# A change to a kernel

A Trainium2 kernel in raw Bass. Each change is traced through the code before it is run; then its result is given, and at the end why.

## The inputs

From the reference program:

~~~python
kernel_name = 'mk_rec_standalone_d1_rec_r8_2b2dd8'
_drawn_inputs = setup_inputs
def setup_inputs(seed: int=0):
    np.random.seed(seed)
    _w = jnp.asarray
    def _rec_inputs():
        import jax
        import jax.numpy as jnp
        _rk = jax.random.key(seed)
        r_features = jax.random.uniform(jax.random.fold_in(_rk, 1), (1024, 2, 5128), jnp.float32, 0.0, 1)
        r_stm = 0.00782532 + 1.00527 * jax.random.normal(jax.random.fold_in(_rk, 2), (1024, 2, 1), jnp.float32)
        return (r_features, r_stm)
    r_features, r_stm = _rec_inputs()
    def _L0_rec_setup():
        import jax, jax.numpy as jnp
        import numpy as np
        B, P, NUM_FEATURES, M = (512, 2, 5128, 512)
        key = jax.random.key(seed)
        ks = jax.random.split(key, 8)
        return {'features': jax.random.uniform(ks[0], (B, P, NUM_FEATURES), dtype=jnp.float32), 'stm': jax.random.normal(ks[1], (B, P, 1), dtype=jnp.float32), 'W_ft': jax.random.normal(ks[2], (M, NUM_FEATURES), dtype=jnp.float32) * 0.01, 'b_ft': jax.random.normal(ks[3], (M,), dtype=jnp.float32) * 0.01, 'W1': jax.random.normal(ks[4], (32, 2 * M), dtype=jnp.float32) * 0.05, 'b1': jax.random.normal(ks[5], (32,), dtype=jnp.float32) * 0.05, 'W2': jax.random.normal(ks[6], (1, 32), dtype=jnp.float32) * 0.1, 'b2': jax.random.normal(ks[7], (1,), dtype=jnp.float32) * 0.1}
    _L0_rec_all = _L0_rec_setup()
    _L0_rec_in = {k: v for k, v in _L0_rec_all.items() if k in ('W_ft', 'b_ft', 'W1', 'b1', 'W2', 'b2')}
    del _L0_rec_all
    return {'r_features': r_features, 'r_stm': r_stm, 'L0_rec_W_ft': _L0_rec_in['W_ft'], 'L0_rec_b_ft': _L0_rec_in['b_ft'], 'L0_rec_W1': _L0_rec_in['W1'], 'L0_rec_b1': _L0_rec_in['b1'], 'L0_rec_W2': _L0_rec_in['W2'], 'L0_rec_b2': _L0_rec_in['b2']}
def setup_inputs(seed=0):
    import zlib
    import numpy as np
    out = dict(_drawn_inputs(seed))
    spreads = {}
    factors = {'L0_rec_b_ft': 2.797}
    for name, (base, spread) in spreads.items():
        noise = np.random.default_rng([zlib.crc32(name.encode()), seed]).standard_normal(out[name].shape)
        drawn = base * np.exp(spread * noise) if base else spread * noise
        out[name] = jnp.asarray(drawn.astype(out[name].dtype))
    for name, factor in factors.items():
        out[name] = (out[name] * factor).astype(out[name].dtype)
    return out
~~~

## The kernel

This version passes the check below.

~~~python
from contextlib import ExitStack
import concourse.bass as bass
from concourse import mybir
F32 = mybir.dt.float32
F32R = mybir.dt.float32r
ALU = mybir.AluOpType
ACT = mybir.ActivationFunctionType
P = 128
BANK = 512
WARM_UP = 22
K_PAIRS = 20
COLS = 1024
MH = 256
PASSES = 3
STEPS = PASSES * K_PAIRS + K_PAIRS // 2
STAGED = 4
OPEN = 12
RAW = 6
RAW_HOME = 4
HI = 3
OPEN_HALVES = ((0, 0), (1, 0), (2, 0), (0, 1), (3, 0), (1, 1), (2, 1), (3, 1)) + tuple(
    (g, pos) for g in range(STAGED, OPEN) for pos in range(2))
TURN = 2 * K_PAIRS
LATE_S2 = STAGED
HALVES = (((0, 0, 0), (1, 1, 4)), ((1, 1, 0), (0, 0, 4)), ((1, 0, 0), (0, 1, 4)), ((0, 0, 0), (1, 1, 0)))
def pass_of(g):
    f = min(g // K_PAIRS, PASSES)
    return f, g - f * K_PAIRS
def feature_net(nc, x_p, w_p, x_rest, w_rest, stm, b_ft, w1_t, b1, w2_t, b2, out):
    L1 = w1_t.shape[2]
    Q = P // L1
    QB = BANK // Q
    M = 2 * MH
    UT = M // P
    PERSP = COLS // BANK
    KT1 = PERSP * UT
    R = 8
    ctx = ExitStack()
    with ctx:
        base = (nc.sbuf_base + 63) // 64 * 64
        place = [base]
        def sb(name, shape, dt=F32, at=None):
            nbytes = 4
            for n in shape[1:]:
                nbytes *= n
            offset = place[0] if at is None else at
            if at is None:
                place[0] += (nbytes + 63) // 64 * 64
            return nc.alloc_sbuf_tensor_at(name, shape, dt, offset=offset)
        def sem(name):
            return ctx.enter_context(nc.semaphore(name))
        CST = 2 * RAW_HOME
        TST = CST + 4
        KEPT = 2 * RAW
        OUT = TST + 8
        xs_at = place[0]
        xs = sb("xs", [P, TST + K_PAIRS, COLS])
        x_lo = [sb("x_lo_home", [P, CST, COLS], F32R, at=xs_at),
                sb("x_lo_early", [P, 4, COLS], F32R, at=xs_at + 4 * CST * COLS),
                sb("x_lo_late", [P, 4, COLS], F32R, at=xs_at + 4 * TST * COLS)]
        ws_at = place[0]
        ws = sb("ws", [P, KEPT + K_PAIRS, MH])
        w_lo = sb("w_lo", [P, RAW, 2, MH], F32R, at=ws_at)
        x_hi = sb("x_hi", [P, HI, 2, COLS], F32R)
        w_hi = sb("w_hi", [P, HI, 2, MH], F32R)
        c_at = place[0]
        c_early = sb("c_early", [P, 2, 2 * COLS])
        c_late = sb("c_late", [P, 2, 2 * COLS], at=xs_at + 4 * CST * COLS)
        c_all = [c_early[:, 0, :], c_early[:, 1, :], c_late[:, 0, :], c_late[:, 1, :]]
        open_x = sb("open_x", [P, STAGED, COLS], at=c_at)
        xr_raw = sb("xr_raw", [P, 2, COLS], at=c_at)
        wr_raw = sb("wr_raw", [P, 3, MH], at=c_at + 8 * COLS)
        xr_low = sb("xr_low", [P, 2, COLS], F32R, at=c_at)
        wr_low = sb("wr_low", [P, 3, MH], F32R, at=c_at + 8 * COLS)
        xr_at = place[0]
        xr = sb("xr", [P, 2, COLS], F32R)
        open_w = sb("open_w", [P, STAGED, MH], at=xr_at)
        wr = sb("wr", [P, 3, MH], F32R)
        stm_at = xs_at + 4 * (TST + 4) * COLS
        stm_all = sb("stm_all", [P, 2, COLS], at=stm_at)
        part = sb("part", [P, 2, BANK], at=stm_at + 8 * COLS)
        hid = sb("hid", [P, 2, QB], at=stm_at + 12 * COLS)
        res = sb("res", [Q, 2, QB], at=stm_at + 13 * COLS)
        b_ft_col = sb("b_ft_col", [P, UT])
        w1_sb = sb("w1_sb", [P, KT1, L1])
        b1_col = sb("b1_col", [P, 1])
        add_up = sb("add_up", [P, L1])
        w2_diag = sb("w2_diag", [P, Q])
        b2_col = sb("b2_col", [Q, 1])
        idle = sb("idle", [P, BANK // 2], mybir.dt.bfloat16)
        sums = ctx.enter_context(nc.psum_tensor("sums", [P, 8, BANK], F32))
        x_loaded = [sem(f"x_loaded{j}") for j in range(RAW)]
        w_loaded = [sem(f"w_loaded{j}") for j in range(RAW)]
        t_loaded = [sem(f"t_loaded{j}") for j in range(RAW)]
        s_loaded = [sem(f"s_loaded{j}") for j in range(RAW)]
        open_w_loaded = [sem(f"open_w_loaded{j}") for j in range(STAGED)]
        open_x_loaded = [sem(f"open_x_loaded{j}") for j in range(STAGED + 1)]
        open_hi = sem("open_hi")
        open_lo = sem("open_lo")
        a_done = sem("a_done")
        x_sum = sem("x_sum")
        w_sum = sem("w_sum")
        s_kept = sem("s_kept")
        x_hi_ready = sem("x_hi_ready")
        w_hi_ready = sem("w_hi_ready")
        x_lo_ready = sem("x_lo_ready")
        w_lo_ready = sem("w_lo_ready")
        step_done = sem("step_done")
        bank_full = sem("bank_full")
        drained = sem("drained")
        seeded = sem("seeded")
        idle_zeroed = sem("idle_zeroed")
        rest_loaded = sem("rest_loaded")
        rest_hi = sem("rest_hi")
        rest_signed = sem("rest_signed")
        rest_low = sem("rest_low")
        rest_ready = sem("rest_ready")
        const_zeroed = sem("const_zeroed")
        add_up_built = sem("add_up_built")
        b_loaded = sem("b_loaded")
        head_loaded = sem("head_loaded")
        stm_loaded = sem("stm_loaded")
        c_sum = sem("c_sum")
        act_ready = sem("act_ready")
        last_sum = sem("last_sum")
        l1_full = sem("l1_full")
        part_ready = sem("part_ready")
        l1_summed = sem("l1_summed")
        hid_ready = sem("hid_ready")
        l2_full = sem("l2_full")
        res_ready = sem("res_ready")
        stored = sem("stored")
        REST_DMAS = P // (2 * R) + Q
        HEAD_DMAS = 2 + 2 * Q
        def slot(g):
            return g % RAW if g < TURN else (g - TURN) % RAW
        def raw_x(g):
            n = slot(g)
            if n < RAW_HOME:
                return 2 * n
            return (CST if g < TURN else TST) + 2 * (n - RAW_HOME)
        def raw_w(g):
            return 2 * slot(g)
        def x_pair(g):
            f, k = pass_of(g)
            i = raw_x(g)
            j = TST + k if f < 2 else i + 1
            return xs[:, i:j + 1:j - i, :]
        def low_x(g):
            n = slot(g)
            if n < RAW_HOME:
                return x_lo[0][:, 2 * n:2 * n + 2, :]
            n = 2 * (n - RAW_HOME)
            return x_lo[1 if g < TURN else 2][:, n:n + 2, :]
        def w_pair(g):
            f, k = pass_of(g)
            i = raw_w(g)
            j = KEPT + k if f == 1 else i + 1
            return ws[:, i:j + 1:j - i, :]
        def loads_x(g):
            f, _ = pass_of(g)
            return 0 if g < STAGED else 2 if f == PASSES else 1
        def loads_w(g):
            f, _ = pass_of(g)
            return 2 if f == PASSES else 1
        def x_count(g):
            return 16 * sum(loads_x(i) for i in range(g + 1) if slot(i) == slot(g))
        def w_count(g):
            return 16 * sum(loads_w(i) for i in range(g + 1) if slot(i) == slot(g))
        def t_count(k):
            return 16 * (k // RAW + 1)
        def later(g):
            return g - OPEN + 1
        def pieces(g, pos):
            if (g, pos) == (0, 0) or (g < STAGED and pos == 1):
                return (0, BANK), (BANK, COLS)
            return ((0, COLS),)
        def halves_before(n):
            return sum(1 + len(pieces(*half)) for half in OPEN_HALVES[:n])
        def x_sums(g):
            return g + 1 + min(g + 1, STAGED)
        def kept_count(g):
            f, k = pass_of(g)
            if f == 0:
                return max(g + 1 - LATE_S2, 0)
            return K_PAIRS - LATE_S2 + k + 1 if f == 1 and k < LATE_S2 else K_PAIRS
        block = ctx.enter_context(nc.Block())
        @block.sync
        def _(sp):
            sp.dma_start(open_x[:, 0, 0:BANK], x_p[0, :, 0, 0:BANK]).then_inc(open_x_loaded[0], 16)
            sp.dma_start(open_x[:, 0, BANK:COLS], x_p[0, :, 0, BANK:COLS]).then_inc(open_x_loaded[STAGED], 16)
            for g, pos in OPEN_HALVES[1:2 * STAGED]:
                if pos == 0:
                    if g > 1:
                        sp.dma_start(open_w[:, g, :], w_p[g, :, 0, :]).then_inc(open_w_loaded[g], 16)
                    sp.dma_start(open_x[:, g, :], x_p[g, :, 0, :]).then_inc(open_x_loaded[g], 16)
                else:
                    sp.dma_start(ws[:, raw_w(g) + 1, :], w_p[g, :, 1, :]).then_inc(w_loaded[g], 16)
                    sp.dma_start(ws[:, KEPT + g, :], w_p[g, :, 2, :]).then_inc(s_loaded[g], 16)
                    sp.dma_start(xs[:, TST + g, :], x_p[g, :, 1, :]).then_inc(t_loaded[g], 16)
            for g in range(STAGED, STEPS):
                f, k = pass_of(g)
                if g in (TURN + RAW_HOME, TURN + RAW_HOME + 1):
                    sp.wait_ge(x_sum, x_sums(TURN + 2 * (g - TURN - RAW_HOME) + 1))
                elif TURN <= g < TURN + RAW_HOME:
                    sp.wait_ge(step_done, g - RAW_HOME + 1)
                elif g >= RAW:
                    sp.wait_ge(step_done, g - RAW + 1)
                i, j, n = raw_w(g), raw_x(g), slot(g)
                if f == 0:
                    sp.dma_start(ws[:, i:i + 2, :], w_p[k, :, 0:2, :]).then_inc(w_loaded[n], 16)
                    sp.dma_start(ws[:, KEPT + k, :], w_p[k, :, 2, :]).then_inc(s_loaded[n], 16)
                    sp.dma_start(xs[:, j, :], x_p[k, :, 0, :]).then_inc(x_loaded[n], 16)
                    sp.dma_start(xs[:, TST + k, :], x_p[k, :, 1, :]).then_inc(t_loaded[n], 16)
                elif f == 1:
                    sp.dma_start(ws[:, i:i + 2, :], w_p[k, :, 0:2, :]).then_inc(w_loaded[n], 16)
                    sp.dma_start(xs[:, j:j + 2, :], x_p[k, :, 1:3, :]).then_inc(x_loaded[n], 16)
                elif f == 2:
                    sp.dma_start(ws[:, i:i + 2, :], w_p[k, :, 2:4, :]).then_inc(w_loaded[n], 16)
                    sp.dma_start(xs[:, j:j + 2, :], x_p[k, :, 2:4, :]).then_inc(x_loaded[n], 16)
                else:
                    for pos in range(2):
                        sp.dma_start(ws[:, i + pos, :], w_p[2 * k + pos, :, 3, :]).then_inc(w_loaded[n], 16)
                        sp.dma_start(xs[:, j + pos, :], x_p[2 * k + pos, :, 3, :]).then_inc(x_loaded[n], 16)
                if g == TURN + 10:
                    sp.wait_ge(x_sum, x_sums(TURN + 5))
                    sp.dma_start(stm_all[:, :, :].rearrange("p h n -> p (h n)"),
                                 stm.rearrange("(a n) -> a n", a=1).broadcast_to([P, 2 * COLS]))\
                        .then_inc(stm_loaded, 16)
            for n, h in enumerate((1, 0)):
                sp.wait_ge(res_ready, n + 1)
                sp.dma_start(out.rearrange("(h q n) -> h q n", h=2, q=Q)[h], res[:, h, :]).then_inc(stored, 16)
            sp.wait_ge(stored, 32)
        @block.gpsimd
        def _(pool):
            pool.memset(add_up[:, :], 0.0).then_inc(add_up_built, 1)
            pool.memset(b1_col[:, :], 0.0).then_inc(const_zeroed, 1)
            pool.memset(w2_diag[:, :], 0.0).then_inc(const_zeroed, 1)
            for g in range(P // L1):
                pool.wait_ge(add_up_built, g + 1)
                pool.affine_select(out=add_up[:, :], in_=add_up[:, :], compare_op=ALU.not_equal, fill=1.0,
                                   base=-L1 * g, pattern=[[-1, L1]], channel_multiplier=1)\
                    .then_inc(add_up_built, 1)
            pool.wait_ge(step_done, 9)
            pool.dma_start(b_ft_col[:, :], b_ft).then_inc(b_loaded, 16)
            pool.dma_start(xr_raw[:, :, :], x_rest).then_inc(rest_loaded, 16)
            pool.dma_start(wr_raw[:, 0:2, :], w_rest).then_inc(rest_loaded, 16)
            pool.dma_start(w1_sb[:, :, :], w1_t).then_inc(head_loaded, 16)
            pool.wait_ge(const_zeroed, 2)
            pool.dma_start(b1_col[0:L1, :], b1).then_inc(head_loaded, 16)
            for q in range(Q):
                pool.dma_start(w2_diag[q * L1:(q + 1) * L1, q:q + 1], w2_t).then_inc(head_loaded, 16)
                pool.dma_start(b2_col[q:q + 1, :], b2).then_inc(head_loaded, 16)
            pool.wait_ge(rest_low, 1)
            for q in range(R, P, 2 * R):
                pool.dma_start(xr[q:q + R, :, :].bitcast(F32), xr_low[q:q + R, :, :].bitcast(F32))\
                    .then_inc(rest_ready, 16)
            pool.wait_ge(rest_low, 2)
            for q in range(2 * R, P, 4 * R):
                pool.dma_start(wr[q:q + 2 * R, :, :].bitcast(F32), wr_low[q:q + 2 * R, :, :].bitcast(F32))\
                    .then_inc(rest_ready, 16)
        @block.scalar
        def _(sc):
            def open_half(n, g, pos):
                if g >= HI:
                    sc.wait_ge(step_done if pos else a_done, g - HI + 1)
                if pos == 0 and g < STAGED:
                    sc.wait_ge(open_w_loaded[g], 16)
                    nc.scalar.activation(w_hi[:, g % HI, 0, :], open_w[:, g, :], ACT.Copy).then_inc(open_hi, 1)
                    sc.wait_ge(open_x_loaded[g], 16)
                    for i, (a, b) in enumerate(pieces(g, 0)):
                        if i:
                            sc.wait_ge(open_x_loaded[STAGED], 16)
                        nc.scalar.activation(x_hi[:, g % HI, 0, a:b], open_x[:, g, a:b], ACT.Copy).then_inc(open_hi, 1)
                elif pos == 0:
                    sc.wait_ge(w_loaded[slot(g)], w_count(g))
                    nc.scalar.activation(w_hi[:, g % HI, 0, :], ws[:, raw_w(g), :], ACT.Copy).then_inc(open_hi, 1)
                    sc.wait_ge(x_loaded[slot(g)], x_count(g))
                    nc.scalar.activation(x_hi[:, g % HI, 0, :], xs[:, raw_x(g), :], ACT.Copy).then_inc(open_hi, 1)
                else:
                    sc.wait_ge(w_sum, g + 1)
                    nc.scalar.activation(w_hi[:, g % HI, 1, :], ws[:, raw_w(g) + 1, :], ACT.Copy)\
                        .then_inc(open_hi, 1)
                    parts = pieces(g, 1)
                    for i, (a, b) in enumerate(parts):
                        sc.wait_ge(x_sum, x_sums(g) - len(parts) + i + 1)
                        nc.scalar.activation(x_hi[:, g % HI, 1, a:b], xs[:, TST + g, a:b], ACT.Copy)\
                            .then_inc(open_hi, 1)
            def round_step(g):
                f, k = pass_of(g)
                sc.wait_ge(step_done, g - HI + 1)
                if f < PASSES:
                    sc.wait_ge(w_sum, g + 1)
                    if f == 1 and k < LATE_S2:
                        sc.wait_ge(s_kept, kept_count(g))
                else:
                    sc.wait_ge(w_loaded[slot(g)], w_count(g))
                nc.scalar.activation(w_hi[:, g % HI, :, :], w_pair(g), ACT.Copy).then_inc(w_hi_ready, 1)
                if f < PASSES:
                    sc.wait_ge(x_sum, x_sums(g))
                else:
                    sc.wait_ge(x_loaded[slot(g)], x_count(g))
                nc.scalar.activation(x_hi[:, g % HI, :, :], x_pair(g), ACT.Copy).then_inc(x_hi_ready, 1)
            def seed(b):
                sc.wait_ge(drained, 16 + b + 1)
                nc.scalar.activation(sums[:, b, :], c_all[0][:, b * BANK:(b + 1) * BANK], ACT.Identity,
                                     bias=b_ft_col[:, b // 2:b // 2 + 1]).then_inc(seeded, 1)
            def drain(f):
                for b in range(8):
                    if b < 7:
                        sc.wait_ge(bank_full, 7 * f + b + 1)
                    else:
                        sc.wait_ge(step_done, K_PAIRS * (f + 1))
                    half, n = divmod(b, 4)
                    src = sums[:, b, :]
                    cols = slice(n * BANK, (n + 1) * BANK)
                    if f == 0:
                        nc.scalar.activation(c_all[half][:, cols], src, ACT.Copy).then_inc(drained, 1)
                    elif f == 1:
                        bias = b_ft_col[:, 2 + n // 2:3 + n // 2]
                        if half == 0:
                            nc.scalar.activation(c_all[2][:, cols], src, ACT.Copy).then_inc(drained, 1)
                        else:
                            nc.scalar.activation(c_all[3][:, cols], src, ACT.Identity, bias=bias)\
                                .then_inc(drained, 1)
                    else:
                        m = 2 * half + n // 2
                        to = xs[:, OUT + 2 * half + n // 2, (n % 2) * BANK:(n % 2 + 1) * BANK]
                        nc.scalar.activation(to, src, ACT.Identity, bias=b_ft_col[:, m:m + 1])\
                            .then_inc(drained, 1)
                        if 1 <= b <= 4:
                            seed(b - 1)
            for g in range(2):
                sc.dma_start(open_w[:, g, :], w_p[g, :, 0, :]).then_inc(open_w_loaded[g], 16)
            for n, (g, pos) in enumerate(OPEN_HALVES):
                open_half(n, g, pos)
            for g in range(OPEN, STEPS):
                if g == 15:
                    sc.wait_ge(rest_loaded, 16 * 2)
                    nc.scalar.activation(xr[:, :, :], xr_raw[:, :, :], ACT.Copy).then_inc(rest_hi, 1)
                    sc.wait_ge(rest_signed, 1)
                    nc.scalar.activation(wr[:, :, :], wr_raw[:, :, :], ACT.Copy).then_inc(rest_hi, 1)
                if g == K_PAIRS + 2:
                    sc.wait_ge(rest_ready, 16 * REST_DMAS)
                    drain(0)
                if g == TURN + 2:
                    sc.wait_ge(b_loaded, 16)
                    drain(1)
                if g == 3 * K_PAIRS + 2:
                    drain(2)
                round_step(g)
            sc.wait_ge(head_loaded, 16 * HEAD_DMAS)
            for n, h in enumerate((1, 0)):
                sc.wait_ge(l1_full, n + 1)
                nc.scalar.activation(part[:, h, :], sums[:, 4 + n, :], ACT.Identity,
                                     bias=b1_col[:, 0:1]).then_inc(part_ready, 1)
        @block.vector
        def _(dve):
            def open_low(n, g, pos):
                before = halves_before(n)
                if pos == 0 and g < STAGED:
                    w_src, x_src = open_w[:, g, :], open_x[:, g, :]
                elif pos == 0:
                    w_src, x_src = ws[:, raw_w(g), :], xs[:, raw_x(g), :]
                else:
                    w_src, x_src = ws[:, raw_w(g) + 1, :], xs[:, TST + g, :]
                dve.wait_ge(open_hi, before + 1)
                nc.vector.tensor_tensor(w_lo[:, slot(g), pos, :], w_src, w_hi[:, g % HI, pos, :].bitcast(F32),
                                        ALU.subtract).then_inc(open_lo, 1)
                for i, (a, b) in enumerate(pieces(g, pos)):
                    dve.wait_ge(open_hi, before + 2 + i)
                    nc.vector.tensor_tensor(low_x(g)[:, pos, a:b], x_src[:, a:b],
                                            x_hi[:, g % HI, pos, a:b].bitcast(F32), ALU.subtract)\
                        .then_inc(open_lo, 1)
            def sums_of(g):
                f, k = pass_of(g)
                i, j, n = raw_w(g), raw_x(g), slot(g)
                staged = g < STAGED
                dve.wait_ge(w_loaded[n], w_count(g))
                if f == 0:
                    if staged:
                        dve.wait_ge(open_w_loaded[g], 16)
                    dve.wait_ge(s_loaded[n], t_count(k))
                    nc.vector.tensor_tensor(ws[:, i + 1, :], ws[:, i + 1, :], ws[:, KEPT + k, :], ALU.add)\
                        .then_inc(w_sum, 1)
                    dve.wait_ge(t_loaded[n], t_count(k))
                    if staged:
                        dve.wait_ge(open_x_loaded[g], 16)
                        if g == 0:
                            dve.wait_ge(open_x_loaded[STAGED], 16)
                    else:
                        dve.wait_ge(x_loaded[n], x_count(g))
                    b11 = open_x[:, g, :] if staged else xs[:, j, :]
                    for a, b in pieces(g, 1):
                        nc.vector.tensor_tensor(xs[:, TST + k, a:b], xs[:, TST + k, a:b], b11[:, a:b],
                                                ALU.subtract).then_inc(x_sum, 1)
                    if k >= LATE_S2:
                        dve.wait_ge(w_sum, g + 1)
                        nc.vector.tensor_tensor(ws[:, KEPT + k, :], ws[:, i + 1, :], ws[:, i, :], ALU.subtract)\
                            .then_inc(s_kept, 1)
                elif f == 1:
                    nc.vector.tensor_tensor(ws[:, i, :], ws[:, i, :], ws[:, i + 1, :], ALU.subtract)\
                        .then_inc(w_sum, 1)
                    if k < LATE_S2:
                        dve.wait_ge(w_sum, g + 1)
                        nc.vector.tensor_tensor(ws[:, KEPT + k, :], ws[:, KEPT + k, :], ws[:, i, :], ALU.subtract)\
                            .then_inc(s_kept, 1)
                    dve.wait_ge(x_loaded[n], x_count(g))
                    nc.vector.tensor_tensor(x_pair(g), xs[:, j + 1:j + 2, :].broadcast_to([P, 2, COLS]),
                                            x_pair(g), ALU.subtract).then_inc(x_sum, 1)
                elif f == 2:
                    dve.wait_ge(s_kept, K_PAIRS)
                    nc.vector.tensor_tensor(ws[:, i + 1, :], ws[:, i + 1, :], ws[:, KEPT + k, :], ALU.subtract)\
                        .then_inc(w_sum, 1)
                    dve.wait_ge(x_loaded[n], x_count(g))
                    nc.vector.tensor_tensor(xs[:, j + 1, :], xs[:, j + 1, :], xs[:, TST + k, :], ALU.subtract)\
                        .then_inc(x_sum, 1)
            def low_step(g):
                dve.wait_ge(s_kept, kept_count(g))
                dve.wait_ge(w_hi_ready, later(g))
                nc.vector.tensor_tensor(w_lo[:, slot(g), :, :], w_pair(g),
                                        w_hi[:, g % HI, :, :].bitcast(F32), ALU.subtract).then_inc(w_lo_ready, 1)
                dve.wait_ge(x_hi_ready, later(g))
                nc.vector.tensor_tensor(low_x(g), x_pair(g),
                                        x_hi[:, g % HI, :, :].bitcast(F32), ALU.subtract).then_inc(x_lo_ready, 1)
            def combine(block_, m, other, after):
                cols = slice(m * COLS, (m + 1) * COLS)
                dve.wait_ge(drained, after)
                nc.vector.tensor_tensor(c_all[block_][:, cols], c_all[block_][:, cols], other, ALU.add)\
                    .then_inc(c_sum, 1)
            def scale(block_, h, m, summed):
                cols = slice(m * COLS, (m + 1) * COLS)
                dve.wait_ge(stm_loaded, 16)
                dve.wait_ge(c_sum, summed)
                nc.vector.tensor_tensor(c_all[block_][:, cols], c_all[block_][:, cols],
                                        stm_all[:, h, :], ALU.mult).then_inc(c_sum, 1)
            def clip(block_, summed):
                dve.wait_ge(c_sum, summed)
                nc.vector.tensor_scalar(c_all[block_][:, :], c_all[block_][:, :], 0.0, 1.0, ALU.max, ALU.min)\
                    .then_inc(act_ready, 1)
            def hidden(n, h):
                dve.wait_ge(l1_summed, n + 1)
                nc.vector.tensor_scalar(hid[:, h, :], sums[:, 6 + n, 0:QB], 0.0, 1.0,
                                        ALU.max, ALU.min).then_inc(hid_ready, 1)
            def result(n, h):
                dve.wait_ge(head_loaded, 16 * HEAD_DMAS)
                dve.wait_ge(l2_full, n + 1)
                nc.vector.tensor_scalar(res[:, h, :], sums[0:Q, 4 + n, 0:QB],
                                        b2_col[:, 0:1], None, ALU.add).then_inc(res_ready, 1)
            nc.vector.memset(idle[:, :], 0.0).then_inc(idle_zeroed, 1)
            for n, (g, pos) in enumerate(OPEN_HALVES):
                if pos if g < STAGED else not pos:
                    sums_of(g)
                open_low(n, g, pos)
            sums_of(OPEN)
            fourth = PASSES * K_PAIRS
            for g in range(OPEN, STEPS):
                if g + 1 < STEPS:
                    sums_of(g + 1)
                if g == 13:
                    dve.wait_ge(rest_loaded, 16 * 2)
                    nc.vector.tensor_scalar(wr_raw[:, 2, :], wr_raw[:, 1, :], -1.0, None, ALU.mult)\
                        .then_inc(rest_signed, 1)
                low_step(g)
                if g == 15:
                    dve.wait_ge(rest_hi, 1)
                    nc.vector.tensor_tensor(xr_low[:, :, :], xr_raw[:, :, :], xr[:, :, :].bitcast(F32),
                                            ALU.subtract).then_inc(rest_low, 1)
                if g == 17:
                    dve.wait_ge(rest_hi, 2)
                    nc.vector.tensor_tensor(wr_low[:, :, :], wr_raw[:, :, :], wr[:, :, :].bitcast(F32),
                                            ALU.subtract).then_inc(rest_low, 1)
                for m in range(2):
                    cols = slice(m * COLS, (m + 1) * COLS)
                    if g == TURN + 5 + m:
                        combine(3, m, c_all[2][:, cols], 16)
                    if g == TURN + 8 + m:
                        dve.wait_ge(c_sum, m + 1)
                        combine(3, m, c_all[1][:, cols], 16)
                    if g == TURN + 14 + m:
                        scale(3, 1, m, m + 3)
                if g == TURN + 17:
                    clip(3, 6)
                if g == fourth + 2:
                    for m in range(2):
                        combine(1, m, xs[:, OUT + m, :], 24)
                if g == fourth + 3:
                    for m in range(2):
                        scale(1, 1, m, m + 7)
                    clip(1, 10)
                if g == fourth + 4:
                    for m in range(2):
                        combine(2, m, xs[:, OUT + 2 + m, :], 24)
                if g == fourth + 5:
                    for m in range(2):
                        scale(2, 0, m, m + 11)
                    clip(2, 14)
            for b in range(4):
                cols = slice(b * BANK, (b + 1) * BANK)
                dve.wait_ge(bank_full, 7 * PASSES + b + 1)
                nc.vector.scalar_tensor_tensor(out=c_all[0][:, cols], in0=sums[:, b, :], scalar=1.0,
                                               in1=stm_all[:, 0, (b % 2) * BANK:(b % 2 + 1) * BANK],
                                               op0=ALU.mult, op1=ALU.mult).then_inc(last_sum, 1)
                dve.wait_ge(last_sum, b + 1)
                nc.vector.tensor_scalar(c_all[0][:, cols], c_all[0][:, cols], 0.0, 1.0, ALU.max, ALU.min)\
                    .then_inc(act_ready, 1)
            hidden(0, 1)
            hidden(1, 0)
            result(0, 1)
            result(1, 0)
        @block.tensor
        def _(pe):
            def product(bank, w, x, m, c, start, stop=False):
                return nc.tensor.matmul(sums[:, bank, :], w[:, m * P:(m + 1) * P], x[:, c * BANK:(c + 1) * BANK],
                                        start=start, stop=stop, skip_group_check=True)
            def operands(g, wpos, xpos):
                return (w_hi[:, g % HI, wpos, :], w_lo[:, slot(g), wpos, :],
                        x_hi[:, g % HI, xpos, :], low_x(g)[:, xpos, :])
            def open_products(n, g, pos):
                before = halves_before(n)
                _, _, bank = HALVES[0][pos]
                wh, wl, xh, xl = operands(g, pos, pos)
                split = len(pieces(g, pos)) > 1
                for c in range(PERSP):
                    if split or c == 0:
                        pe.wait_ge(open_hi, before + 2 + c)
                    for m in range(2):
                        product(bank + m * 2 + c, wh, xh, m, c, g == 0)
                pe.wait_ge(open_lo, before + 1)
                for m in range(2):
                    for c in range(PERSP):
                        product(bank + m * 2 + c, wl, xh, m, c, False)
                for c in range(PERSP):
                    if split or c == 0:
                        pe.wait_ge(open_lo, before + 2 + c)
                    for m in range(2):
                        mm = product(bank + m * 2 + c, wh, xl, m, c, False)
                mm.then_inc(step_done if pos else a_done, 1)
            def step(g):
                f, k = pass_of(g)
                last = g == STEPS - 1 or (f < PASSES and k == K_PAIRS - 1)
                for n, (wpos, xpos, bank) in enumerate(HALVES[f]):
                    wh, wl, xh, xl = operands(g, wpos, xpos)
                    first = k == 0 and (n == 0 or f < PASSES)
                    start = first and (f == 0 or (f == 1 and bank == 4))
                    if n == 0:
                        pe.wait_ge(w_hi_ready, later(g))
                        pe.wait_ge(x_hi_ready, later(g))
                        if last:
                            pe.wait_ge(w_lo_ready, later(g))
                            pe.wait_ge(x_lo_ready, later(g))
                    for m in range(2):
                        for c in range(PERSP):
                            b = bank + m * 2 + c
                            if first:
                                if f < PASSES:
                                    pe.wait_ge(drained, 8 * (f - 1) + b + 1)
                                else:
                                    pe.wait_ge(seeded, b + 1)
                            product(b, wh, xh, m, c, start)
                            if last and f < PASSES:
                                product(b, wh, xl, m, c, False)
                                mm = product(b, wl, xh, m, c, False, stop=True)
                                if not (n == 1 and m == 1 and c == PERSP - 1):
                                    mm.then_inc(bank_full, 1)
                        if last and f < PASSES:
                            continue
                        if n == 0 and m == 0 and not last:
                            pe.wait_ge(w_lo_ready, later(g))
                            pe.wait_ge(x_lo_ready, later(g))
                        for c in range(PERSP):
                            product(bank + m * 2 + c, wh, xl, m, c, False)
                        for c in range(PERSP):
                            mm = product(bank + m * 2 + c, wl, xh, m, c, False)
                mm.then_inc(step_done, 1)
            def closing():
                g = STEPS - 1
                pe.wait_ge(w_lo_ready, later(g))
                pe.wait_ge(x_lo_ready, later(g))
                for m in range(2):
                    for c in range(PERSP):
                        b = m * 2 + c
                        for pos in range(2):
                            wh, wl, xh, xl = operands(g, pos, pos)
                            product(b, wh, xh, m, c, False)
                            product(b, wh, xl, m, c, False)
                            mm = product(b, wl, xh, m, c, False, stop=pos == 1)
                        mm.then_inc(bank_full, 1)
                add_halves(0, 1, True)
                add_halves(1, 0, False)
                for b in range(3):
                    first_layer_of_bank(b)
                first_layer_of_bank(3).then_inc(l1_summed, 1)
                second_layer(0, 1)
                second_layer(1, 0)
            def rest_rows(bank, w_block, h):
                for m in range(2):
                    for c in range(PERSP):
                        q = 32 * (m * 2 + c)
                        nc.tensor.matmul(sums[:, bank + m * 2 + c, :], wr[q:q + 32, w_block, m * P:(m + 1) * P],
                                         xr[q:q + 32, h, c * BANK:(c + 1) * BANK], start=False, stop=False,
                                         skip_group_check=True)
            def first_layer(n, h, block_, mg, start, stop):
                for m in range(2):
                    for c in range(PERSP):
                        q = (c * 2 + m) * L1
                        mm = nc.tensor.matmul(sums[q:q + L1, 4 + n, :], w1_sb[:, c * UT + 2 * mg + m, :],
                                              c_all[block_][:, (m * 2 + c) * BANK:(m * 2 + c + 1) * BANK],
                                              start=start, stop=stop)
                return mm
            def first_layer_of_bank(b):
                m, c = divmod(b, PERSP)
                pe.wait_ge(act_ready, 3 + b + 1)
                for q in range(Q):
                    mm = nc.tensor.matmul(sums[q * L1:(q + 1) * L1, 7, 0:QB], w1_sb[:, c * UT + m, :],
                                          c_all[0][:, b * BANK + q * QB:b * BANK + (q + 1) * QB],
                                          start=False, stop=b == 3, skip_group_check=True)
                return mm
            def add_halves(n, h, whole):
                pe.wait_ge(part_ready, n + 1)
                for q in range(Q):
                    mm = nc.tensor.matmul(sums[q * L1:(q + 1) * L1, 6 + n, 0:QB], add_up[:, :],
                                          part[:, h, q * QB:(q + 1) * QB], start=True, stop=whole,
                                          skip_group_check=True)
                if whole:
                    mm.then_inc(l1_summed, 1)
            def second_layer(n, h):
                pe.wait_ge(hid_ready, n + 1)
                nc.tensor.matmul(sums[0:Q, 4 + n, 0:QB], w2_diag[:, :], hid[:, h, :],
                                 start=True, stop=True).then_inc(l2_full, 1)
            pe.wait_ge(idle_zeroed, 1)
            for _ in range(WARM_UP):
                nc.tensor.matmul(sums[:, 7, 0:BANK // 2], idle[:, 0:P], idle[:, :], start=True, stop=True)
            for n, (g, pos) in enumerate(OPEN_HALVES):
                open_products(n, g, pos)
            for g in range(OPEN, STEPS - 1):
                step(g)
                if g == K_PAIRS + 9:
                    pe.wait_ge(rest_ready, 16 * REST_DMAS)
                    rest_rows(4, 1, 1)
                if g == TURN + 9:
                    rest_rows(0, 0, 1)
                    rest_rows(4, 1, 0)
                    rest_rows(4, 2, 1)
            pe.wait_ge(head_loaded, 16 * HEAD_DMAS)
            pe.wait_ge(add_up_built, 1 + Q)
            pe.wait_ge(drained, 24)
            pe.wait_ge(act_ready, 2)
            first_layer(0, 1, 1, 0, True, False)
            first_layer(0, 1, 3, 1, False, True).then_inc(l1_full, 1)
            pe.wait_ge(act_ready, 3)
            first_layer(1, 0, 2, 1, True, True).then_inc(l1_full, 1)
            rest_rows(0, 0, 0)
            closing()
def kernel(**inputs):
    import numpy as np
    import concourse.bacc as bacc
    from concourse.bass_utils import run_bass_kernel_spmd
    arr = {k: np.asarray(v) for k, v in inputs.items()}
    x = arr["r_features"]
    w = arr["L0_rec_W_ft"]
    B, PERSP, F = x.shape
    half = B // 2
    full = 2 * K_PAIRS * P
    x_t = x.reshape(2, half, PERSP, F).transpose(3, 0, 2, 1).reshape(F, 2, PERSP * half)
    x_k = x_t[:full].reshape(K_PAIRS, 2, P, 2, COLS)
    x_p = np.stack([x_k[:, 0, :, 0], x_k[:, 0, :, 1], x_k[:, 1, :, 1], x_k[:, 1, :, 0]], axis=2)
    w_k = w.T[:full].reshape(K_PAIRS, 2, P, 2, MH)
    w_p = np.stack([w_k[:, 0, :, 0], w_k[:, 0, :, 1], w_k[:, 1, :, 1], w_k[:, 1, :, 0]], axis=2)
    rest = F - full
    x_rest = np.ascontiguousarray(np.tile(x_t[full:], (P // rest, 1, 1)))
    w_rest = np.ascontiguousarray(np.tile(w.T[full:].reshape(rest, 2, MH), (P // rest, 1, 1)))
    laid_out = {
        "x_p": np.ascontiguousarray(x_p),
        "w_p": np.ascontiguousarray(w_p),
        "x_rest": x_rest,
        "w_rest": w_rest,
        "stm": np.ascontiguousarray(
            arr["r_stm"].reshape(2, half, PERSP).transpose(0, 2, 1)).reshape(-1),
        "b_ft": np.ascontiguousarray(arr["L0_rec_b_ft"].reshape(-1, 128).T),
        "w1_t": np.ascontiguousarray(arr["L0_rec_W1"].T.reshape(-1, 128, 32).transpose(1, 0, 2)),
        "b1": arr["L0_rec_b1"].reshape(-1, 1),
        "w2_t": np.ascontiguousarray(arr["L0_rec_W2"].T),
        "b2": arr["L0_rec_b2"].reshape(1, 1),
    }
    nc = bacc.Bacc("TRN2", target_bir_lowering=False, num_devices=1, dynamic_dma_scratch_size=4096)
    args = [nc.dram_tensor(k, a.shape, mybir.dt.from_np(a.dtype), kind="ExternalInput").ap()
            for k, a in laid_out.items()]
    out = nc.dram_tensor("out", (B,), F32, kind="ExternalOutput").ap()
    feature_net(nc, *args, out)
    r = run_bass_kernel_spmd(nc, [laid_out], core_ids=[0])
    return r.results[0]["out"].reshape(B, 1)
~~~

## The check

Each version is built for the chip and then run in the instruction-level simulator with its race detector on. The run must end, and the outputs must be finite and agree with the reference within bounds. A version can fail by a data race, a semaphore race, a deadlock, NaN or inf, wrong values, a read of memory that it has not written, or a refusal by the build. The simulator fills memory that was never written with NaN and refuses most reads of bytes that still belong to an earlier tile.

## Change 1, to the kernel above

~~~diff
--- before.py
+++ after.py
@@ -7,6 +7,7 @@
 ACT = mybir.ActivationFunctionType
 P = 128
 BANK = 512
+HALF = 256
 WARM_UP = 22
 K_PAIRS = 20
 COLS = 1024
@@ -22,6 +23,7 @@
     (g, pos) for g in range(STAGED, OPEN) for pos in range(2))
 TURN = 2 * K_PAIRS
 LATE_S2 = STAGED
+CLOSING = ((0, 0, 0, BANK), (1, 1, 0, BANK), (2, 2, 0, BANK), (3, 3, 0, HALF), (3, 4, HALF, BANK))
 HALVES = (((0, 0, 0), (1, 1, 4)), ((1, 1, 0), (0, 0, 4)), ((1, 0, 0), (0, 1, 4)), ((0, 0, 0), (1, 1, 0)))
 def pass_of(g):
     f = min(g // K_PAIRS, PASSES)
@@ -109,6 +111,8 @@
         bank_full = sem("bank_full")
         drained = sem("drained")
         seeded = sem("seeded")
+        half_moved = sem("half_moved")
+        rest_added = sem("rest_added")
         idle_zeroed = sem("idle_zeroed")
         rest_loaded = sem("rest_loaded")
         rest_hi = sem("rest_hi")
@@ -354,6 +358,9 @@
                 sc.wait_ge(l1_full, n + 1)
                 nc.scalar.activation(part[:, h, :], sums[:, 4 + n, :], ACT.Identity,
                                      bias=b1_col[:, 0:1]).then_inc(part_ready, 1)
+            sc.wait_ge(rest_added, 1)
+            sc.wait_ge(part_ready, 1)
+            nc.scalar.activation(sums[:, 4, HALF:BANK], sums[:, 3, HALF:BANK], ACT.Copy).then_inc(half_moved, 1)
         @block.vector
         def _(dve):
             def open_low(n, g, pos):
@@ -495,13 +502,13 @@
                     for m in range(2):
                         scale(2, 0, m, m + 11)
                     clip(2, 14)
-            for b in range(4):
-                cols = slice(b * BANK, (b + 1) * BANK)
-                dve.wait_ge(bank_full, 7 * PASSES + b + 1)
-                nc.vector.scalar_tensor_tensor(out=c_all[0][:, cols], in0=sums[:, b, :], scalar=1.0,
-                                               in1=stm_all[:, 0, (b % 2) * BANK:(b % 2 + 1) * BANK],
+            for n, (b, src, lo, hi) in enumerate(CLOSING):
+                cols = slice(b * BANK + lo, b * BANK + hi)
+                dve.wait_ge(bank_full, 7 * PASSES + n + 1)
+                nc.vector.scalar_tensor_tensor(out=c_all[0][:, cols], in0=sums[:, src, lo:hi], scalar=1.0,
+                                               in1=stm_all[:, 0, (b % 2) * BANK + lo:(b % 2) * BANK + hi],
                                                op0=ALU.mult, op1=ALU.mult).then_inc(last_sum, 1)
-                dve.wait_ge(last_sum, b + 1)
+                dve.wait_ge(last_sum, n + 1)
                 nc.vector.tensor_scalar(c_all[0][:, cols], c_all[0][:, cols], 0.0, 1.0, ALU.max, ALU.min)\
                     .then_inc(act_ready, 1)
             hidden(0, 1)
@@ -574,32 +581,36 @@
                             mm = product(bank + m * 2 + c, wl, xh, m, c, False)
                 mm.then_inc(step_done, 1)
             def closing():
-                g = STEPS - 1
-                pe.wait_ge(w_lo_ready, later(g))
-                pe.wait_ge(x_lo_ready, later(g))
-                for m in range(2):
-                    for c in range(PERSP):
-                        b = m * 2 + c
+                pe.wait_ge(w_lo_ready, later(STEPS - 1))
+                pe.wait_ge(x_lo_ready, later(STEPS - 1))
+                for n, (b, dst, lo, hi) in enumerate(CLOSING):
+                    m, c = divmod(b, PERSP)
+                    if dst != b:
+                        pe.wait_ge(half_moved, 1)
+                    for g in (STEPS - 2, STEPS - 1):
                         for pos in range(2):
                             wh, wl, xh, xl = operands(g, pos, pos)
-                            product(b, wh, xh, m, c, False)
-                            product(b, wh, xl, m, c, False)
-                            mm = product(b, wl, xh, m, c, False, stop=pos == 1)
-                        mm.then_inc(bank_full, 1)
+                            for w, x in ((wh, xh), (wh, xl), (wl, xh)):
+                                mm = nc.tensor.matmul(sums[:, dst, lo:hi], w[:, m * P:(m + 1) * P],
+                                                      x[:, c * BANK + lo:c * BANK + hi], start=False,
+                                                      stop=g == STEPS - 1 and pos == 1, skip_group_check=True)
+                    mm.then_inc(bank_full, 1)
                 add_halves(0, 1, True)
                 add_halves(1, 0, False)
-                for b in range(3):
-                    first_layer_of_bank(b)
-                first_layer_of_bank(3).then_inc(l1_summed, 1)
+                for n, (b, _, lo, hi) in enumerate(CLOSING):
+                    mm = first_layer_of_bank(n, b, lo // QB, hi // QB)
+                mm.then_inc(l1_summed, 1)
                 second_layer(0, 1)
                 second_layer(1, 0)
             def rest_rows(bank, w_block, h):
                 for m in range(2):
                     for c in range(PERSP):
                         q = 32 * (m * 2 + c)
-                        nc.tensor.matmul(sums[:, bank + m * 2 + c, :], wr[q:q + 32, w_block, m * P:(m + 1) * P],
-                                         xr[q:q + 32, h, c * BANK:(c + 1) * BANK], start=False, stop=False,
-                                         skip_group_check=True)
+                        mm = nc.tensor.matmul(sums[:, bank + m * 2 + c, :],
+                                              wr[q:q + 32, w_block, m * P:(m + 1) * P],
+                                              xr[q:q + 32, h, c * BANK:(c + 1) * BANK], start=False, stop=False,
+                                              skip_group_check=True)
+                return mm
             def first_layer(n, h, block_, mg, start, stop):
                 for m in range(2):
                     for c in range(PERSP):
@@ -608,10 +619,10 @@
                                               c_all[block_][:, (m * 2 + c) * BANK:(m * 2 + c + 1) * BANK],
                                               start=start, stop=stop)
                 return mm
-            def first_layer_of_bank(b):
+            def first_layer_of_bank(n, b, q_from, q_to):
                 m, c = divmod(b, PERSP)
-                pe.wait_ge(act_ready, 3 + b + 1)
-                for q in range(Q):
+                pe.wait_ge(act_ready, 3 + n + 1)
+                for q in range(q_from, q_to):
                     mm = nc.tensor.matmul(sums[q * L1:(q + 1) * L1, 7, 0:QB], w1_sb[:, c * UT + m, :],
                                           c_all[0][:, b * BANK + q * QB:b * BANK + (q + 1) * QB],
                                           start=False, stop=b == 3, skip_group_check=True)
@@ -633,7 +644,7 @@
                 nc.tensor.matmul(sums[:, 7, 0:BANK // 2], idle[:, 0:P], idle[:, :], start=True, stop=True)
             for n, (g, pos) in enumerate(OPEN_HALVES):
                 open_products(n, g, pos)
-            for g in range(OPEN, STEPS - 1):
+            for g in range(OPEN, STEPS - 2):
                 step(g)
                 if g == K_PAIRS + 9:
                     pe.wait_ge(rest_ready, 16 * REST_DMAS)
@@ -642,6 +653,7 @@
                     rest_rows(0, 0, 1)
                     rest_rows(4, 1, 0)
                     rest_rows(4, 2, 1)
+            rest_rows(0, 0, 0).then_inc(rest_added, 1)
             pe.wait_ge(head_loaded, 16 * HEAD_DMAS)
             pe.wait_ge(add_up_built, 1 + Q)
             pe.wait_ge(drained, 24)
@@ -650,7 +662,6 @@
             first_layer(0, 1, 3, 1, False, True).then_inc(l1_full, 1)
             pe.wait_ge(act_ready, 3)
             first_layer(1, 0, 2, 1, True, True).then_inc(l1_full, 1)
-            rest_rows(0, 0, 0)
             closing()
 def kernel(**inputs):
     import numpy as np
~~~

### Trace

1. The diff, hunk by hunk.
   - `HALF = 256` and `CLOSING` add five entries (bank of the output, PSUM bank, column range).
   - Two semaphores are new: `half_moved`, `rest_added`.
   - ScalarE, after its two `part` activations, copies bank 3 columns 256:512 to bank 4 columns 256:512.
   - VectorE's closing loop runs over `CLOSING`: five turns on `bank_full`, `last_sum`, `act_ready`, `c_all[0]`, `stm_all`.
   - `closing()` multiplies steps 68 and 69 for each entry; `rest_rows` returns its last matmul; `first_layer_of_bank` takes a range of q.
   - The PE loop ends at `STEPS - 2`.
   - `rest_rows(0, 0, 0)` moves ahead of the first-layer products and increments `rest_added`.

2. Loop bounds. STEPS = 3*20 + 10 = 70, so PE now runs `step` for 12..67. `step_done` ends at 12 + 56 = 68. Does any wait ask for more? `round_step(69)` waits for `g - HI + 1` = 67. SP at g = 69 waits for 64. `drain(2)` waits for 60. All are met, and no wait of the removed step 68 is needed elsewhere.

3. Are the operands of 68 and 69 both alive in `closing`? `x_hi` and `w_hi` use g % 3: 68 is 2, 69 is 0, 67 is 1. Slot 0 was last used by 66, and `sc.wait_ge(step_done, g - HI + 1)` covers that. The low parts use `slot`: 28 % 6 = 4 and 29 % 6 = 5, so `x_lo_late` rows 0:2 and 2:4, at TST..TST+3. `stm_all` starts at TST + 4. No load comes after g = 69, so nothing overwrites them.

4. The waits for these operands are `w_lo_ready` and `x_lo_ready` at `later(69)` = 58. VectorE increments once per `low_step` from 12, so 58 includes step 68. Each low part was formed after VectorE waited on the matching high part, so the high parts of both steps are ready too.

5. Products. `HALVES[3]` is `((0, 0, 0), (1, 1, 0))`: both positions go to banks 0..3. `closing` takes g = 68, 69, pos = 0, 1 and the three pairs hi·hi, hi·lo, lo·hi, so 12 matmuls per entry. That equals what step 68 and the old closing made together. `x[:, c * BANK + lo:c * BANK + hi]` for b = 3 is m = 1, c = 1: columns 512:768, then 768:1024. Widths are 512 or 256, one bank each, with F32R operands in SBUF as before.

6. Counts. `bank_full` is 7 per pass for three passes, 21, since step 69 never ran in `step` and 68 is not `last`. VectorE's waits are 22, 23, 24, 25, 26, and PE makes five increments. `last_sum` waits 1..5. `act_ready` is 3 from the clips and then 4..8; `first_layer_of_bank` waits `3 + n + 1`, last 8. `l1_summed` gets one from `add_halves(0, 1, True)` and one from the last matmul of n = 4, so 2.

7. Column ranges. Q = 128/32 = 4, QB = 128. Entry 3 gives q 0..1, entry 4 gives q 2..3; q = 2 reads `c_all[0]` columns 1536 + 256 on, which VectorE wrote as `b * BANK + lo` = 1792. `stm_all` for b = 3 is 512:768 and 768:1024. Each fits.

8. Does accumulation in bank 4 start from the copy? The fifth entry has `start=False`. `first_layer(0, 1, 1, 0, True, False)` wrote bank 4 with start on all four 32-partition quadrants and all 512 columns, so the bits are set; the later product there has start False and leaves them set. The Trainium skill's PSUM page states that ScalarE writes neither set nor clear the bits, and a matmul without `first_mm` adds where the bit is set. The matmuls therefore add onto the copied half. `second_layer(0, 1)` clears bits of bank 4 in quadrant 0, but comes after the wait for `act_ready` 8, when VectorE has read that half.

9. Does the copy take finished sums? Bank 3's last writers before it are step 67 and the last matmul of `rest_rows(0, 0, 0)` (m = 1, c = 1). `then_inc(rest_added, 1)` sits on that matmul, and the TensorE page states that MATMULs complete in program order. The later PE writes to columns 256:512 of bank 3 are none. Was bank 4 free? `sc.wait_ge(part_ready, 1)` follows the read of bank 4 by the first `part`, itself after `l1_full`. Both operands are fp32 in PSUM, which ScalarE may read and write.

10. Moved `rest_rows`. It now runs before `drained` 24. Its banks 0..3 were released by `seeded` at step 60, and `rest_ready` was awaited at step 29. Addition in another order changes only rounding. The four row tiles go to four different banks.

11. Can a cycle form? ScalarE's copy waits on `rest_added` and `part_ready`, and neither needs anything from `closing`. PE's `half_moved` wait comes at n = 4. `add_halves` needs `part_ready` 2, which ScalarE gives before the copy. No loop of waits exists.

12. Bank sharing. Entry n = 3 writes bank 3 columns 0:256 on PE, while the copy reads bank 3 columns 256:512. `if dst != b: pe.wait_ge(half_moved, 1)` stands only at n = 4, so what keeps the two apart? No semaphore does. The bytes are disjoint, but the PSUM page warns that collision goes by bank and quadrant. In time: the copy becomes issuable after the two `part` activations, the second of which needs `l1_full` 2. From there ScalarE has one 512-column activation and one 256-column copy, about 1 µs by the ScalarE page. PE must first finish entries 0, 1 and 2, which are 36 matmuls of 512 columns, several µs even at the warm rate of about 0.216 µs each. The accesses do not meet in time on this schedule. VectorE's read of bank 3 for n = 3 comes later still. A detector that asks for semaphore order per bank would object; one that goes by overlapping bytes or by simultaneous access would not.

13. The other banks: VectorE reads bank 3's first half while PE writes bank 4, after `half_moved`; the reading of bank 4 follows `bank_full` 26. `first_layer_of_bank` writes go to bank 7, `add_halves` to 6 and 7. No further sharing appears.

14. Weighing: counts, operands, bits and columns all close. The riskiest access is the ScalarE copy of half of bank 3. Its data are closed by `rest_added` and by `pe.wait_ge(half_moved, 1)` before the accumulation in bank 4. The bank overlap of step 12 is left open by semaphores but separated by about 36 matmuls and disjoint bytes. The forecast is a pass, with a reported bank conflict as the main alternative.

Verdict before the run: it passes the check (chance of passing: 70 in 100).

### Result

The version failed with a data race.

~~~text
PsumBankConflict: PSUM bank conflict (core 0): PE WRITE(sums) and the earlier Activation READ(sums) both use PSUM bank 3, partitions 0-31, and nothing orders them: the earlier instruction is Activation instruction #204 and engine PE is only synchronized with Activation instructions through #201.
Prior Instruction I-896 : ACT Activation wait:S[part_ready]>=1 out=[dt.float32@sums_set+2304:[[4096, 128], [1, 256]]] in=[dt.float32@sums_set+1792:[[4096, 128], [1, 256]], 0, 1, 0] func=ActivationFunctionType.Copy  update:S[half_moved]++1
Current Instruction I-3792 :  PE Matmult out=[dt.float32@sums_set+1536:[[4096, 128], [1, 256]]] in=[dt.float32r@x_hi_55_set+4608:[[6144, 128], [1, 256]], dt.float32r@w_hi_56_set+1152:[[1536, 128], [1, 128]]] start_tensor_calc=False stop_tensor_calc=False tile_size=(128, 128) tile_position=(0, 0) 
~~~

## Trying a fix

Step 12 found it: PE's write I-3792 to bank 3, columns 0:256, is entry n = 3; Activation #204 reads columns 256:512, and PE is synchronized only through #201. The wait on `half_moved` must precede entry 3, the first bank 3 write after the copy.

~~~diff
--- before.py
+++ after.py
@@ -586,5 +586,5 @@
                 for n, (b, dst, lo, hi) in enumerate(CLOSING):
                     m, c = divmod(b, PERSP)
-                    if dst != b:
+                    if b == 3:
                         pe.wait_ge(half_moved, 1)
                     for g in (STEPS - 2, STEPS - 1):
~~~

Both entries with b = 3 now follow `half_moved` 1, so no PE write to bank 3 can meet the copy; VectorE's read of bank 3 follows through `bank_full` 25. No cycle arises, since `rest_added`, `l1_full` 2 and `part_ready` 1 are all reached before `closing`. No count changes. What remains is a fault hidden behind the first, most likely in the accumulation onto the copied half of bank 4, whose written-bits should be set. Chance of passing: 88 in 100.

The patched version passed the check.

The run confirms that waiting on `half_moved` before entry 3 removes the reported conflict and that nothing hidden behind it shows; the patched version was not run on a chip. The patch cures the fault. It gives up only the overlap of the copy with entry 3; entries 0 to 2 may still overlap it. At entry 4 the wait is now redundant. The try says that `part_ready` 1 is reached before `closing`; nothing orders it so, but ScalarE supplies it without needing anything from `closing`, so there is still no cycle. No other place needs mending.

## Why change 1 failed

The deciding rule is that two engines' accesses to one PSUM bank and quadrant need an order, even at disjoint columns; the message applies it, and the Trainium skill's PSUM page guards by bank × quadrant, not by address.

Before the change, ScalarE last touched bank 3 in `seed(3)`, which PE awaited through `seeded`, and VectorE read it only after `bank_full` 25.

On a chip the PSUM page makes simultaneous access an error with wrong data. Here 36 matmuls stand before the write, so an overlap looks unlikely, but no semaphore excludes it (not run).

The trace in hindsight. Step 12 found the exact pair and wrote "No semaphore does", then let the estimate of 36 matmuls against about 1 µs stand in for an order. It left open whether the detector might ask only for overlapping bytes or simultaneous access, although the PSUM rule that it cites goes by bank and quadrant. A duration is not an order.

Between PE's last `l1_full` increment and the first `dst` 3 product, PE waits only on `w_lo_ready` and `x_lo_ready`, which VectorE increments; neither depends on the copy.

Step 12's remark that VectorE's read of bank 3 "comes later still" is again a statement of time: in the failing version `bank_full` 25 follows entry 3 and not the copy, so that read was also unordered with it. The patched version orders that pair too. Step 13's "No further sharing appears" passes over it as well.

Step 14 did call the copy the riskiest access and a bank conflict the main alternative, but it still let disjoint bytes and 36 matmuls outweigh the missing order. The counts of steps 2, 4 and 6 hold.

To carry over. When a change makes an engine read or write part of a PSUM bank that another engine also uses, look for an order through semaphores, direct or by way of a third engine, between that access and the other engine's accesses anywhere in the same bank and quadrant, reads included; disjoint columns and a comfortable time margin do not order the accesses.
